# A change to a kernel

A Trainium2 kernel in Tile for eight cores. Each change is traced through the code before it is run; then its result is given, and at the end why.

## The inputs

From the reference program:

~~~python
kernel_name = 'mk_conv_preact_d2_conv_nhwc64_81653b'
_drawn_inputs = setup_float32
def setup_float32(seed: int = 0):
    np.random.seed(seed)
    _w = jnp.asarray
    def _rec_inputs():
        import jax
        import jax.numpy as jnp
        _gk = jax.random.key(0)
        x = -0.000125 + 0.9999 * jax.random.normal(jax.random.fold_in(_gk, 1), (8, 256, 256, 64), jnp.float32)
        return x
    x = _rec_inputs()
    def _L0_conv_setup():
        import jax, jax.numpy as jnp
        import numpy as np
        B, H, W, C = (8, 256, 256, 64)
        M1, M2 = (32, 32)
        SCALE = 1.0 / (C * C)
        def _compl_mul2d(inp, weights):
            return jnp.einsum('bxyi,ioxy->bxyo', inp, weights)
        key = jax.random.key(0)
        ku, k1, k2, k3, k4 = jax.random.split(key, 5)
        u = jax.random.normal(ku, (B, H, W, C), dtype=jnp.float32)
        wshape = (C, C, M1, M2)
        w_pos_r = SCALE * jax.random.normal(k1, wshape, dtype=jnp.float32)
        w_pos_i = SCALE * jax.random.normal(k2, wshape, dtype=jnp.float32)
        w_neg_r = SCALE * jax.random.normal(k3, wshape, dtype=jnp.float32)
        w_neg_i = SCALE * jax.random.normal(k4, wshape, dtype=jnp.float32)
        return {'u': u, 'w_pos_r': w_pos_r, 'w_pos_i': w_pos_i, 'w_neg_r': w_neg_r, 'w_neg_i': w_neg_i}
    _L0_conv_all = _L0_conv_setup()
    _L0_conv_in = {k: v for k, v in _L0_conv_all.items() if k in ('w_pos_r', 'w_pos_i', 'w_neg_r', 'w_neg_i', )}
    del _L0_conv_all
    def _L1_conv_setup():
        import jax, jax.numpy as jnp
        import numpy as np
        from jax import lax
        N, H, W, C_IN = (16, 112, 112, 64)
        C_OUT, KSIZE, STRIDE, PAD = (64, 3, 1, 1)
        key = jax.random.key(0)
        kx, kw = jax.random.split(key)
        x = jax.random.normal(kx, (N, H, W, C_IN), dtype=jnp.float32)
        fan_in = KSIZE * KSIZE * C_IN
        fan_out = KSIZE * KSIZE * C_OUT
        std = np.sqrt(2.0 / (fan_in + fan_out)).astype(np.float32)
        kernels = jax.random.normal(kw, (C_OUT, KSIZE, KSIZE, C_IN), dtype=jnp.float32) * std
        return {'x': x, 'kernels': kernels, 'mode': 0}
    _L1_conv_all = _L1_conv_setup()
    _L1_conv_in = {k: v for k, v in _L1_conv_all.items() if k in ('kernels', )}
    del _L1_conv_all
    return {
        "x": x,
        "L0_conv_w_pos_r": _L0_conv_in["w_pos_r"],
        "L0_conv_w_pos_i": _L0_conv_in["w_pos_i"],
        "L0_conv_w_neg_r": _L0_conv_in["w_neg_r"],
        "L0_conv_w_neg_i": _L0_conv_in["w_neg_i"],
        "L1_conv_kernels": _L1_conv_in["kernels"],
    }
def setup_float32(seed=0):
    import zlib
    import numpy as np
    out = dict(_drawn_inputs(seed))
    spreads = {}
    factors = {'L0_conv_w_pos_r': 64.0,
     'L0_conv_w_pos_i': 64.0,
     'L0_conv_w_neg_r': 64.0,
     'L0_conv_w_neg_i': 64.0}
    for name, (base, spread) in spreads.items():
        noise = np.random.default_rng([zlib.crc32(name.encode()), seed]).standard_normal(out[name].shape)
        drawn = base * np.exp(spread * noise) if base else spread * noise
        out[name] = jnp.asarray(drawn.astype(out[name].dtype))
    for name, factor in factors.items():
        out[name] = (out[name] * factor).astype(out[name].dtype)
    return out
def setup_inputs():
    return {k: jnp.asarray(v).astype(jnp.bfloat16) for k, v in setup_float32(0).items()}
~~~

## The kernel

This version passes the check below. Lines that stand in the diff are not repeated here, as marked.

~~~python
import numpy as np
import ml_dtypes
import concourse.bass as bass
from concourse import mybir
# ... lines 5 to 11 stand in the diff
ACT = mybir.ActivationFunctionType
ALU = mybir.AluOpType
EPS = 1e-5
N = 256
def input_shard_spec():
    ax = ("core_a", "core_b", "hbm")
    spec = {"x": (ax, None, None, None)}
    for k in ("pos_r", "pos_i", "neg_r", "neg_i"):
        spec["L0_conv_w_" + k] = (None, None, None, ax)
    return spec
def _constants():
    bf = ml_dtypes.bfloat16
    t = np.arange(N)
    th = 2 * np.pi / N
    cat = lambda *a: np.concatenate(a, axis=1)
    fh = np.zeros((N, 66))
    for k in range(33):
        fh[:, 2 * k] = np.cos(th * k * t)
        fh[:, 2 * k + 1] = np.sin(th * k * t)
    fh = fh.reshape(2, 128, 66).transpose(1, 0, 2).reshape(128, -1)
    kx = np.arange(32)
    wb = cat(np.cos(th * np.outer(t, kx)), np.sin(th * np.outer(t, kx)))
    wb = wb.reshape(2, 128, 64).transpose(1, 0, 2).reshape(128, -1)
    i64, z64 = np.eye(64), np.zeros((64, 64))
    perm = cat(np.eye(128), np.block([[z64, i64], [-i64, z64]]),
               np.block([[i64, z64], [z64, -i64]]), np.block([[z64, i64], [i64, z64]]))
    binv = np.zeros((64, 2, N))
    sb = np.zeros((N, 3, 64))
    vec = np.zeros((64, 2))
    for j in range(4):
        for R in range(8):
            k = 4 * R + j
            e = 1.0 if k == 0 else 2.0
            cs, sn = np.cos(th * k * t), np.sin(th * k * t)
            p = j * 16 + R * 2
            binv[p, 0], binv[p + 1, 0] = e * cs, -e * sn
            binv[p, 1], binv[p + 1, 1] = e * sn, e * cs
            sb[:, 0, p], sb[:, 0, p + 1] = cs, -sn
            sb[:, 1, p], sb[:, 1, p + 1] = -sn, -cs
            sb[:, 2, p], sb[:, 2, p + 1] = sn, cs
            sb[:, :, p:p + 2] *= 2 * e
            vec[p:p + 2, 0] = 0.5 if k == 0 else 2.0
    vec[0, 1], vec[1, 1] = 1.0, -1.0
    sb = sb.reshape(2, 128, 3, 64).transpose(1, 0, 2, 3).reshape(128, -1)
    ky = np.array([k if k < 32 else -(k - 31) for k in range(64)])
    hb = np.concatenate([np.cos(th * np.outer(ky, t)), -np.sin(th * np.outer(ky, t))], axis=0) / (N * N)
    vp = np.zeros((128, 9))
    for h in range(2):
        vp[64 * h:64 * h + 64, h] = 1.0
        vp[64 * h:64 * h + 64, 2 + h] = vec[:, 0]
        vp[64 * h:64 * h + 64, 4 + h] = vec[:, 1]
        vp[64 * h, 6 + h] = 1.0
    vp[:, 8] = 1.0
    cc = np.arange(128) % 64
    same = (cc[:, None] // 2 == cc[None, :] // 2).astype(np.float32)
# ... lines 67 to 93 stand in the diff
    with tc.sbuf_pool(name="sb", bufs=1) as sp, tc.psum_pool(name="ps", bufs=1) as pp:
        def at(off, shape, dt, nm):
            return sp.tile(shape, dt, name=nm, offset=off)
        def bank(i, shape, nm):
            return pp.tile(shape, F32, name=nm, offset=2048 * i)
        XS, YR, WR, RR, OS, RING, MN, CN = 0, 65536, 98304, 131072, 155648, 163840, 180480, 186624
        xs = at(XS, [128, 2, N, 64], BF, "xs")
        A = at(YR, [128, 2, 66, 64], BF, "A")
        xsrc = at(YR + 16896, [128, 2, 8, 4, 32], BF, "xsrc")
        C = at(YR + 20992, [128, 33, 2, 32], BF, "C")
        A0 = at(YR + 29440, [128, 2, 64], F32, "A0")
        part = at(RR, [128, 2, 7, 66], F32, "part")
# ... lines 106 to 114 stand in the diff
            t = at(o, shape, dt, nm)
            n = int(np.prod(shape[1:])) * (4 if dt == F32 else 2)
            o += (n + 31) // 32 * 32
            return t
# ... lines 119 to 125 stand in the diff
        small = const([128, 32], F32, "small")
# ... lines 127 to 147 stand in the diff
        def late_loads():
# ... lines 149 to 160 stand in the diff
        S.activation(out=sm(12), in_=sm(11), func=ACT.Sqrt)
        ENG3 = {mybir.EngineType.PE, mybir.EngineType.DVE, mybir.EngineType.Activation}
        order = tc.manual_schedule(engines=ENG3)
        order.__enter__()
        def warm(n, b, nc_=512):
            pd = bank(b, [128, 512], "pd")
            for _ in range(n):
                PE.matmul(pd[:, 0:nc_], lhsT=fht[:].rearrange("p a q -> p (a q)")[:, 0:128],
                          rhs=xs[:, 0, 0:8, :].rearrange("p w c -> p (w c)")[:, 0:nc_], start=True, stop=True)
        sqs = {}
        def square(wc, hc, pc, eng):
            sqs[wc, hc, pc] = at((RR + 8192 if hc else RING) + 2048 * pc, [128, 1024], BF, "sq")
            w0 = wc * 128 + pc * 16
            xv = xs[:, hc, w0:w0 + 16, :].rearrange("p w c -> p (w c)")
            o_ = sqs[wc, hc, pc][:]
            if eng is S:
                S.activation(out=o_, in_=xv, func=ACT.Square)
            else:
                eng.tensor_tensor(out=o_, in0=xv, in1=xv, op=ALU.mult)
        def gsums(wc, hc, pcs):
# ... lines 181 to 187 stand in the diff
                PE.matmul(pa[:, ci, :], lhsT=xs[:, hc, wc * 128:(wc + 1) * 128, c0 + ci], rhs=fht[:, hc, :],
                          start=(first and ci == 0), stop=not first, skip_group_check=True)
        def evac_a(pa, wc, c0, eng, part=None):
            nch = min(7, 64 - c0)
            dst = A[:, wc, :, c0:c0 + nch].rearrange("p q c -> p c q")
            if part is not None:
                V.tensor_tensor(out=dst, in0=pa[:, 0:nch, :], in1=part[:, 0:nch, :], op=ALU.add)
                V.tensor_tensor(out=A0[:, wc, c0:c0 + nch], in0=pa[:, 0:nch, 0], in1=part[:, 0:nch, 0], op=ALU.add)
                return
            copy = S.copy if eng is S else V.tensor_copy
            copy(out=dst, in_=pa[:, 0:nch, :])
            copy(out=A0[:, wc, c0:c0 + nch], in_=pa[:, 0:nch, 0])
        pd = bank(7, [48, 8], "pad")
        for _ in range(PAD):
            PE.matmul(pd[:], lhsT=onesb[:], rhs=onesb[:, 0:8], start=True, stop=True)
        gsum = bank(7, [128, 1], "gsum")[:]
        ng = 1
        pas = []
        for b in range(7):
            pas.append(bank(b, [128, 7, 66], "pa"))
            hdft(pas[b], 0, 0, 7 * b, True)
        for pc in range(8):
            square(0, 0, pc, (S, G, V, S, G, V, S, V)[pc])
        gsums(0, 0, (0, 2, 3, 5, 6, 7, 1, 4))
        for pc in (0, 1, 2, 4):
            square(0, 1, pc, (S, G, V, S, G, V, S, V)[pc])
        for b in range(7):
            hdft(pas[b], 0, 1, 7 * b, False)
            evac_a(pas[b], 0, 7 * b, (V, S)[b % 2])
        for b in range(7, 10):
            pa = bank(b - 7, [128, 7, 66], "pa")
            hdft(pa, 0, 0, 7 * b, True)
            hdft(pa, 0, 1, 7 * b, False)
            evac_a(pa, 0, 7 * b, (S, V, S)[b - 7])
        for pc in (3, 6, 5, 7):
            square(0, 1, pc, (S, G, V, S, G, V, G, V)[pc])
        gsums(0, 1, (0, 2, 1, 4, 3, 5, 7, 6))
        V.tensor_copy(out=sm(14), in_=gsum)
        for b in range(8, 10):
            pa = bank(b - 4, [128, 7, 66], "pa")
            hdft(pa, 1, 0, 7 * b, True)
            nch = min(7, 64 - 7 * b)
            (V.tensor_copy if b == 8 else S.copy)(out=part[:, b - 8, 0:nch, :], in_=pa[:, 0:nch, :])
        for pc in range(8):
            square(1, 0, pc, (S, G, V, S, G, V, V, V)[pc])
        pas = []
        for b in range(7):
            pas.append(bank((0, 1, 2, 3, 6, 4, 5)[b], [128, 7, 66], "pa"))
            hdft(pas[b], 1, 0, 7 * b, True)
        last = bank(7, [128, 512], "last")
        gsum = last[:, 464:512]
        pas.append(last[:, 0:462].rearrange("p (c q) -> p c q", c=7))
        hdft(pas[7], 1, 0, 49, True)
        for pc in range(4):
            square(1, 1, pc, (S, G, V, V)[pc])
        square(1, 1, 4, S)
# ... lines 244 to 253 stand in the diff
            evac_a(pa, 1, 7 * b, V, part[:, b - 8])
        V.memset(WT[1][:, 0, 0, 0:1], 0.0)
        load_w(nc.sync, 1, 0, 0, 64)
        load_w(nc.sync, 1, 1, 0, 32)
        pws = [bank((3, 4, 5, 6, 0)[g], [128, 8, 64], "pw") for g in range(5)]
        def wdft(g, wc):
            for ki in range(min(8, 33 - 8 * g)):
                k = 8 * g + ki
                PE.matmul(pws[g][:, ki, :], lhsT=A[:, wc, 2 * k:2 * k + 2, :].rearrange("p t c -> p (t c)"),
                          rhs=wb[:, wc, :], start=(wc == 0 and ki == 0), stop=(wc == 1), skip_group_check=True)
        def evac_c(g, eng):
            nk = min(8, 33 - 8 * g)
# ... lines 266 to 283 stand in the diff
        ex2, mean, sumx, r1, dc = sm(4), sm(5), sm(6), sm(9), sm(10)
        V.tensor_copy(out=sm(4, 3), in_=pst[:, 0:3])
# ... lines 286 to 297 stand in the diff
            sg, h = divmod(b, 2)
            k0 = 16 * h + sg
            pp_ = bank((1, 7, 3, 4)[b], [128, 16, 32], "pperm")
            for t in range(2):
                PE.matmul(pp_[:], lhsT=perm[:, 2 * sg + t], rhs=C[:, k0:k0 + 16, t, :], start=(t == 0), stop=(t == 1))
            dst = xsrc[:, sg, :, :, 16 * h:16 * h + 16].rearrange("p s l k -> p k s l")
            src = pp_[:].rearrange("p k (s l) -> p k s l", s=8)
            if b % 2:
                V.tensor_scalar(out=dst, in0=src, scalar1=r1, scalar2=None, op0=ALU.mult)
            else:
                S.activation(out=dst, in_=src, func=ACT.Copy, scale=r1)
            if b == 3:
                kp = at(RR + 22592, [64, 832], BF, "kp")
                for i in range(4):
                    G.memset(kp[:, 256 * i:256 * i + 64], 0.0)
                V.memset(WT[1][64:128, 32, 0, 0:1], 0.0)
                late_loads()
            if b == 1:
                V.tensor_copy(out=xsrc[0:64, 0, 0, 0, 0:1], in_=dc[0:64, :])
        with tc.collective(replica_groups=GROUPS, shared_outs=[xr[:, 0, 0], xr[:, 1, 0]], sems=2) as cc:
            tots = [cc.remote_dma_broadcast_einops(
                xr[:, sg, 0].rearrange("p s l k -> p s (l k)"), xsrc[:, sg].rearrange("p s l k -> p s (l k)"),
                remote_sem=cc.sems[sg], rearrange="R p S f -> S p R f") or 16 for sg in range(2)]
            for sg in range(2):
                cc.wait_inc(cc.sems[sg], tots[sg], acquire=[xr[:, sg, 0]])
        def spectrum(t, k0, nk, b, o0):
            for oh in range(2):
                for wc in range(2):
                    PE.matmul(b[64 * oh:64 * oh + 64, o0:o0 + 32 * nk], lhsT=sb[:, wc, t, :],
                              rhs=A[:, wc, 2 * k0 + t:2 * (k0 + nk - 1) + t + 1:2, 32 * oh:32 * oh + 32],
                              start=(wc == 0 and o0 == 0), stop=(wc == 1), tile_position=(0, 64 * oh),
                              skip_group_check=True)
        spec = [[bank(b, [128, 512], "spec") for b in p] for p in ((5, 6), (0, 2))]
        sp32 = bank(1, [128, 64], "spec")
        for h in range(2):
            for t in range(2):
                spectrum(t, 16 * h, 16, spec[h][t], 0)
        for t in range(2):
            spectrum(t, 32, 1, sp32, 32 * t)
        sn = at(RR + 20480, [128, 33, 32], BF, "sn")
        for h in range(2):
            S.copy(out=sn[:, 16 * h:16 * h + 16].rearrange("p k c -> p (k c)"), in_=spec[h][1][:])
        S.copy(out=sn[:, 32], in_=sp32[:, 32:64])
        def combine(sg, h, k0, k1, b):
            d0 = 32 * sg + 16 * h + k0 - sg
            dst = xhat[:, :, d0:d0 + k1 - k0].rearrange("p c k -> p k c")
            V.tensor_tensor(out=dst, in0=b[0][:, 32 * k0:32 * k1].rearrange("p (k c) -> p k c", c=32),
                            in1=sn[:, 16 * h + k0:16 * h + k1], op=(ALU.add, ALU.subtract)[sg])
        PE.matmul(bank(7, [128, 8], "w0")[:], lhsT=eye, rhs=WT[0][:, 0:64:8, 0, 0], start=True, stop=True)
        for sg in range(2):
            V.tensor_scalar(out=xr[0:64, sg, 1], in0=xr[64:128, sg, 0], scalar1=-1.0, scalar2=None, op0=ALU.mult)
            V.tensor_copy(out=xr[64:128, sg, 1], in_=xr[0:64, sg, 0])
        combine(0, 0, 0, 16, spec[0])
        combine(1, 0, 1, 16, spec[0])
        V.tensor_tensor(out=xhat[:, :, 63], in0=sp32[:, 0:32], in1=sn[:, 32], op=ALU.subtract)
        combine(0, 1, 0, 16, spec[1])
# ... lines 354 to 360 stand in the diff
                    f0 = (k // 32) * 2048 + (j % 2) * 32 + k % 32
# ... lines 362 to 388 stand in the diff
                        PE.matmul(py[oh][64 * ri:64 * ri + 64, ci, :], lhsT=ost[rows, c0 + ci, :],
# ... lines 390 to 402 stand in the diff
        prs = at(WR + 8192, [128, 32, 32], BF, "prs")
        pvs = at(WR + 20480, [128, 32], F32, "pvs")
        pvm = at(WR + 20608, [128, 32], F32, "pvm")
# ... lines 406 to 457 stand in the diff
                PE.matmul(pt[:, q, :], lhsT=yv, rhs=hb, start=(q == 0), stop=False, skip_group_check=True)
                for hc in range(2):
                    xv = xs[:, hc, 2 * jp:2 * jp + 2, :].rearrange("p w c -> p (w c)")
                    PE.matmul(pt[:, q, hc * 128:hc * 128 + 128], lhsT=xv, rhs=eye,
                              start=False, stop=True, skip_group_check=True)
            return pt
        def x1t_evac(u, jb, pt, eng):
            dst = ring[u % 8][:, 2 * jb:2 * jb + 2, 1:257]
            if eng is V:
                V.tensor_scalar(out=dst, in0=pt[:], scalar1=nm2, scalar2=None, op0=ALU.add)
            else:
                S.activation(out=dst, in_=pt[:], func=ACT.Identity, bias=nm2, scale=1.0)
        def make_half(h):
            x1t_evac(h // 2, h % 2, x1t_mm(h // 2, h % 2), S)
        def conv(w0, nw, hc, dst):
            nonlocal nconv
# ... lines 474 to 480 stand in the diff
            for n, (kh, j, a, b, off) in enumerate(todo):
                PE.matmul(pc[:, a:b + 1, :].rearrange("p w o -> p (w o)"),
                          lhsT=ring[(j // 4) % 8][:, j % 4, hc * 128 + kh:hc * 128 + kh + 128],
                          rhs=wconv[:, kh, off * 64:(off + b - a + 1) * 64],
                          start=(n == 0), stop=(n == len(todo) - 1), skip_group_check=True)
            V.tensor_tensor(out=dst, in0=pc[:], in1=bias[:].unsqueeze(1).broadcast_to([128, nw, 64]), op=ALU.add)
        mno = 0
        stores = []
        def send(cc, sem, rv, k, w0, nw, hc, mn):
            for arm in tc.SwitchCoreId([mybir.EngineType.Pool], n=NARM):
                rank = arm.logical % 8
                base = arm.logical - rank
                if rank == 0:
                    cc.wait_entry_barrier(synchronizes=[rv[:]])
                    tot = 0
                    for r in range(1, 8):
                        src = logical_to_physical_core_id(base + r, arm.node_id_4, trn_type="TRN2")
                        tot += bin(get_dma_mask_from_physical(src, arm.pa.phys)).count("1")
                    cc.wait_inc(sem, tot, acquire=[rv[:]])
                else:
                    dst = logical_to_physical_core_id(base, arm.node_id_4, trn_type="TRN2")
                    pa = PhysicalAddress.from_phys(dst, node_id=arm.node_id_4)
                    mask = get_dma_mask_from_physical(arm.pa.phys, dst)
                    cc.remote_dma(rv[:, rank - 1, :], mn[:].rearrange("p w o -> p (w o)"),
                                  remote_sem=sem, pid=pa.pnc, routing_id=pa.rid, dma_engine_mask=mask)
            hs, ws = slice(hc * 128, hc * 128 + 128), slice(w0, w0 + nw)
            nc.sync.dma_start(out=out[0, hs, ws, :], in_=mn[:], cond=(pid == 0))
            def store():
                nc.sync.dma_start(out=out[1:8, hs, ws, :].rearrange("b h w c -> h b (w c)"), in_=rv[:],
                                  cond=(pid == 0))
            stores.append(store)
            while len(stores) > (k < 12):
                stores.pop(0)()
# ... lines 514 to 544 stand in the diff
        order.__enter__()
# ... lines 546 to 552 stand in the diff
            nonlocal made, mno
            if mno + nw * 128 > 6144:
                mno = 0
            mn = at(MN + mno, [128, nw, 64], BF, "mn")
            mno += nw * 128
            for i in range(0, nw, 8):
                need = max((w + n) // 4 + 1 for w, n in flat[nconv:nconv + 2])
                while made < min(64, need):
                    while y_todo and y_todo[0][0] <= 4 * made:
                        make_y(*y_todo.pop(0))
                        y_at.pop(0)
                    make_half(made)
                    made += 1
                conv(w0 + i, min(8, nw), hc, mn[:, i:min(i + 8, nw), :])
                if y_at and nconv >= y_at[0]:
                    make_y(*y_todo.pop(0))
# ... lines 569 to 581 stand in the diff
~~~

## The check

Each version is built for the chip and then run in the instruction-level simulator with its race detector on. The run must end, and the outputs must be finite and agree with the reference within bounds. A version can fail by a data race, a semaphore race, a deadlock, NaN or inf, wrong values, a read of memory that it has not written, or a refusal by the build. The simulator fills memory that was never written with NaN and refuses most reads of bytes that still belong to an earlier tile. Tile gives a tile its slot at its first write; tiles of one tag take their slots in the order in which the code first writes them, while other ready work may be reordered; a deadlock over slots is found when the kernel is built. The race detector takes semaphore waits and drains, with what follows from them, as order. Queue order serves between TensorE's matmuls and transposes, except in the row-tile case below; on another engine it does not order a compute instruction's write after an earlier compute instruction's read, whatever the distance. It also counts as data races, when nothing orders them, two engines on one PSUM bank and 32-partition quadrant, reads included; two matmuls from different row tiles of one tiling mode into one bank and quadrant; and two Pool instructions in which different Q7 cores both read or both write the same 16 partitions, the cores being counted from each operand's start partition. A wait on an engine's compute instruction covers its earlier compute instructions. Most reads of SBUF or PSUM bytes last written under another tensor's name are refused, padding included.

## Change 1, to the kernel above

~~~diff
--- before.py
+++ after.py
@@ -5,7 +5,7 @@
 from concourse.libnrt import (PhysicalAddress, get_dma_mask_from_physical, logical_to_physical_core_id)
 from concourse.kernels.custom_comms.mesh import tile_mesh_alltoall_device
 NARM = 128
-PAD = 108
+PAD = 132
 GROUPS = [list(range(8))]
 BF = mybir.dt.bfloat16
 F32 = mybir.dt.float32
@@ -67,27 +67,19 @@
     gm2 = np.zeros((128, 256))
     for h in range(2):
         gm2[0:32, 128 * h:128 * h + 128] = same[32 * h:32 * h + 32, :] / (2.0 * N * N)
-    kb = cat(wb, perm, sb, hb, vp, gm2).astype(bf)
-    cc = np.arange(128) % 64
-    same = (cc[:, None] // 2 == cc[None, :] // 2).astype(np.float32)
-    kf = np.zeros((128, 128 + 128 + 64 + 32 + 128), np.float32)
-    kf[:, 0:128] = same / (2.0 * N * N)
-    kf[0:64, 128:256] = (np.arange(64)[:, None] == cc[None, :])
-    kf[0:64, 256:320] = np.eye(64)
     grp = (np.arange(16)[:, None] + 16 * np.arange(2)[None, :]).reshape(-1)
-    kf[:, 320:352] = (cc[:, None] // 2 == grp[None, :]) / float(N) ** 4
-    kf[:, 352:480] = 1.0
+    gsel = (cc[:, None] // 2 == grp[None, :]) / float(N) ** 4
+    kb = cat(wb, perm, sb, same / (2.0 * N * N), hb, vp, gm2, gsel).astype(bf)
     binv2 = np.concatenate([binv.reshape(64, -1)] * 2, axis=0)
-    return fh.astype(bf), kb, binv2.astype(bf), kf
+    return fh.astype(bf), kb, binv2.astype(bf)
 def kernel(tc, ins, outs):
     nc = tc.nc
     out = outs[0]
     pid = nc.sync.partition_id()
-    fh_np, kb_np, binv_np, kf_np = _constants()
+    fh_np, kb_np, binv_np = _constants()
     fh_d = nc.inline_tensor(fh_np, name="kfh")
     kb_d = nc.inline_tensor(kb_np, name="kb")
     binv_d = nc.inline_tensor(binv_np, name="kbinv")
-    kf_d = nc.inline_tensor(kf_np, name="kf")
     x_d = ins["x"]
     kern_d = ins["L1_conv_kernels"]
     V, S, G, PE = nc.vector, nc.scalar, nc.gpsimd, nc.tensor
@@ -106,9 +98,10 @@
         Y = at(YR, [128, N, 64], BF, "Y")
         WT = [at(WR + 16384 * i, [128, 64, 32, 4], BF, f"W{i}") for i in range(2)]
         xr = at(RR, [128, 2, 2, 8, 4, 32], BF, "xr")
-        osrc = at(RR + 8192, [128, 64, 64], BF, "osrc")
+        osrc = at(RR + 8192, [128, 2, 64, 32], BF, "osrc")
         xhat = at(RR + 16384, [128, 32, 64], BF, "xhat")
         ost = at(OS, [128, 32, 64], BF, "ost")
+        osta = at(MN, [128, 2, 32, 32], BF, "osta")
         o = CN
         def const(shape, dt, nm):
             nonlocal o
@@ -119,7 +112,8 @@
         fht = const([128, 2, 66], BF, "fht")
         kb = const([128, kb_np.shape[1]], BF, "kbt")
         binv = const([128, 2, N], BF, "binvt")
-        kf = const([128, kf_np.shape[1]], F32, "kft")
+        bnb = const([128, 2, 2, 32], BF, "bnb")
+        kf = const([128, 480], F32, "kft")
         wbase = const([128, 3, 256], BF, "wbase")
         wconv = const([128, 3, 256], BF, "wconv")
         bias = const([128, 64], F32, "bias")
@@ -127,21 +121,19 @@
         wb = kb[:, 0:128].rearrange("p (a f) -> p a f", a=2)
         perm = kb[:, 128:640].rearrange("p (t f) -> p t f", t=4)
         eye = perm[:, 0]
-        hb = kb[:, 1024:1280]
+        hb = kb[:, 1152:1408]
         sb = kb[:, 640:1024].rearrange("p (a t f) -> p a t f", a=2, t=3)
-        vhalf, vsq, vpp = (kb[:, 1280 + 2 * i:1312 + 2 * i] for i in range(3))
-        vdc = kb[:, 1286:1288]
+        vhalf, vsq, vpp = (kb[:, 1408 + 2 * i:1440 + 2 * i] for i in range(3))
+        vdc = kb[:, 1414:1416]
         gmat, dupm, eye64f = kf[:, 0:128], kf[0:64, 128:256], kf[0:64, 256:320]
         gsel, onesf = kf[:, 320:352], kf[:, 352:480]
-        gm2b = kb[0:32, 1289:1545].rearrange("p (h f) -> p h f", h=2)
+        gm2b = kb[0:32, 1417:1673].rearrange("p (h f) -> p h f", h=2)
         nc.scalar.dma_start(out=fht[:].rearrange("p a q -> p (a q)"), in_=fh_d[:, :])
-        nc.scalar.dma_start(out=kb[:, 0:128], in_=kb_d[:, 0:128])
         for wc, hc, w0, w1 in ((0, 0, 0, 128), (0, 1, 0, 128), (1, 0, 0, 128), (1, 1, 0, 64), (1, 1, 64, 96),
                                (1, 1, 96, 128)):
             nc.sync.dma_start(out=xs[:, hc, wc * 128 + w0:wc * 128 + w1, :],
                               in_=x_d[0, hc * 128:(hc + 1) * 128, wc * 128 + w0:wc * 128 + w1, :])
-        nc.sync.dma_start(out=kf[:], in_=kf_d[:, :])
-        nc.sync.dma_start(out=kb[:, 128:1024], in_=kb_d[:, 128:1024])
+        nc.sync.dma_start(out=kb[:, 0:1152], in_=kb_d[:, 0:1152])
         def load_w(eng, i, q, o0, o1):
             eng.dma_start(out=WT[i][64 * q:64 * q + 64, o0:o1],
                           in_=ins[f"L0_conv_w_{('pos', 'neg')[i]}_{'ri'[q]}"][:, o0:o1, :, :])
@@ -149,12 +141,14 @@
             load_w(nc.sync, 1, 1, 32, 64)
             nc.sync.dma_start(out=kp[:, 64:832].rearrange("o (a f) -> o a f", a=3)[:, :, 0:192],
                               in_=kern_d[:, :, :, :].rearrange("o a b i -> o a (b i)"))
-            nc.sync.dma_start(out=kb[:, 1024:], in_=kb_d[:, 1024:])
+            nc.sync.dma_start(out=kb[:, 1152:], in_=kb_d[:, 1152:])
             nc.sync.dma_start(out=binv[:].rearrange("p a f -> p (a f)"), in_=binv_d[:, :])
         load_w(nc.sync, 0, 0, 0, 64)
         load_w(nc.sync, 0, 1, 0, 64)
         onesb = const([128, 48], BF, "onesb")
         V.memset(onesb[:], 1.0)
+        G.memset(bnb[:], 0.0)
+        G.memset(onesf, 1.0)
         sm = lambda i, n=1: small[:, i:i + n]
         V.memset(sm(11), EPS)
         V.memset(small[64:128, 1:2], 0.0)
@@ -181,7 +175,7 @@
             for pc in pcs:
                 for q in range(8):
                     PE.matmul(gsum[:, 0:ng], lhsT=sqs[wc, hc, pc][:, q * 128:q * 128 + 128], rhs=onesb[:, 0:ng],
-                              start=((wc, hc, pc, q) == (0, 0, 0, 0)), stop=((hc, q) == (1, 7)),
+                              start=((wc, hc, pc, q) in ((0, 0, 0, 0), (1, 1, 4, 0))), stop=((hc, q) == (1, 7)),
                               skip_group_check=True)
         def hdft(pa, wc, hc, c0, first):
             for ci in range(min(7, 64 - c0)):
@@ -244,10 +238,21 @@
         square(1, 1, 5, V)
         square(1, 1, 6, V)
         square(1, 1, 7, S)
-        gsums(1, 0, (0, 2, 5, 1, 3, 6, 7))
+        gsums(1, 0, (0, 2, 5, 1, 3, 6, 7, 4))
+        V.tensor_scalar(out=sm(15), in0=gsum[:, 0:1], scalar1=sm(14), scalar2=None, op0=ALU.add)
+        for dst, src in ((gmat, kb[:, 1024:1152]), (dupm[:, 0:64], eye[0:64, 0:64]), (dupm[:, 64:128], eye[0:64, 0:64]),
+                         (eye64f, eye[0:64, 0:64])):
+            G.tensor_copy(out=dst, in_=src)
+        def add_squares(a, b, eng):
+            eng.tensor_tensor(out=sqs[1, 1, a][:], in0=sqs[1, 1, a][:], in1=sqs[1, 1, b][:], op=ALU.add)
+        add_squares(1, 0, G)
         for b in range(8):
             hdft(pas[b], 1, 1, 7 * b, False)
             evac_a(pas[b], 1, 7 * b, (V, S, S, V, S, S, V, S)[b])
+            if b == 0:
+                add_squares(2, 3, V)
+            if b == 3:
+                add_squares(6, 5, V)
         for b in range(8, 10):
             pa = bank((0, 1)[b - 8], [128, 7, 66], "pa")
             hdft(pa, 1, 1, 7 * b, True)
@@ -266,18 +271,20 @@
             (S.copy if eng is S else V.tensor_copy)(
                 out=C[:, 8 * g:8 * g + nk].rearrange("p k t f -> p (k t f)"),
                 in_=pws[g][:, 0:nk, :].rearrange("p k f -> p (k f)"))
-        gsums(1, 0, (4,))
+        gsum = bank(2, [128, 48], "gsum2")[:]
         ng = 48
-        gsums(1, 1, (0, 2, 3, 1, 4, 5))
-        psx = bank(2, [64, 1], "psx")
+        gsums(1, 1, (4, 7, 2, 1, 6))
+        V.tensor_scalar(out=sm(0), in0=gsum[:, 0:1], scalar1=sm(15), scalar2=None, op0=ALU.add)
+        wdft(0, 0)
+        wdft(0, 1)
+        psx = bank(1, [64, 1], "psx")
         for wc in range(2):
             PE.matmul(psx[:], lhsT=A0[:, wc, :], rhs=onesf[:, 0:1], start=(wc == 0), stop=(wc == 1))
         V.tensor_copy(out=small[0:64, 1:2], in_=psx[:])
-        gsums(1, 1, (6, 7))
-        V.tensor_scalar(out=sm(0), in0=gsum[:, 0:1], scalar1=sm(14), scalar2=None, op0=ALU.add)
-        wdft(0, 0)
-        wdft(0, 1)
         evac_c(0, S)
+        wdft(1, 0)
+        wdft(1, 1)
+        evac_c(1, V)
         pst = bank(2, [128, 3], "pst")
         PE.matmul(pst[:, 0:2], lhsT=gmat, rhs=sm(0, 2), start=True, stop=True, skip_group_check=True)
         PE.matmul(pst[:, 2:3], lhsT=dupm, rhs=small[0:64, 1:2], start=True, stop=True, skip_group_check=True)
@@ -286,12 +293,13 @@
         V.scalar_tensor_tensor(out=sm(7), in0=mean, scalar=mean, in1=ex2, op0=ALU.mult, op1=ALU.subtract,
                                reverse1=True)
         V.tensor_scalar(out=sm(7), in0=sm(7), scalar1=0.0, scalar2=EPS, op0=ALU.max, op1=ALU.add)
-        S.activation(out=sm(7), in_=sm(7), func=ACT.Sqrt)
-        for g in range(1, 5):
+        for g in range(2, 5):
             wdft(g, 0)
             wdft(g, 1)
             evac_c(g, (S, V, S, S, V)[g])
-        V.reciprocal(out=r1, in_=sm(7))
+            if g == 2:
+                S.activation(out=sm(7), in_=sm(7), func=ACT.Sqrt)
+                V.reciprocal(out=r1, in_=sm(7))
         V.scalar_tensor_tensor(out=dc, in0=mean, scalar=-float(N * N), in1=sumx, op0=ALU.mult, op1=ALU.add)
         V.tensor_tensor(out=dc, in0=dc, in1=r1, op=ALU.mult)
         for b in range(4):
@@ -354,7 +362,7 @@
         combine(1, 1, 0, 16, spec[1])
         xrv = xr[:].rearrange("p g q b l k -> p (g q b l k)")
         for g in range(8):
-            pm = bank((3, 4, 7, 5, 6, 1, 0, 2)[g], [128, 8, 64], "pm")
+            pm = bank((3, 4, 7, 6, 2, 5, 1, 0)[g], [128, 8, 64], "pm")
             for ki in range(8):
                 k = 8 * g + ki
                 for j in range(4):
@@ -362,27 +370,27 @@
                     PE.matmul(pm[32 * j:32 * j + 32, ki, :], lhsT=xrv[:, f0:f0 + 31 * 64 + 1:64],
                               rhs=WT[k // 32][:, :, k if k < 32 else 63 - k, j], start=True, stop=True,
                               tile_position=(0, 32 * j), skip_group_check=True)
-            dst = osrc[:, :, 8 * g:8 * g + 8].rearrange("p o k -> p k o")
-            if g in (3, 5, 6):
+            dst = osrc[:, g // 4, :, 8 * (g % 4):8 * (g % 4) + 8].rearrange("p o k -> p k o")
+            if g == 5:
                 V.tensor_copy(out=dst, in_=pm[:])
             else:
                 S.copy(out=dst, in_=pm[:])
-        warm(8, 6)
-        with tc.collective(replica_groups=GROUPS, shared_outs=[ost[:]], sems=1) as cc:
-            tot = 0
-            for oh in range(2):
-                for j in range(4):
-                    tot += cc.remote_dma_broadcast_einops(
-                        ost[64 * oh + 16 * j:64 * oh + 16 * j + 16].rearrange("p o k -> p (o k)"),
-                        osrc[32 * j + j // 2:32 * j + 31 + j // 2:2, 32 * oh:32 * oh + 32].rearrange("p o k -> p (o k)"),
-                        remote_sem=cc.sems[0], rearrange="R (q S) f -> S (R q) f", sizes={"q": 2}) or 16
-            cc.wait_inc(cc.sems[0], tot, acquire=[ost[:]])
-        def make_y(w0, nw, c0, b0=2, later=None, mid=None):
+        with tc.collective(replica_groups=GROUPS, shared_outs=[osta[:, 0], osta[:, 1]], sems=2) as cc:
+            for kh in range(2):
+                tot = 0
+                for oh in range(2):
+                    for jp in range(2):
+                        r0 = 64 * jp + jp
+                        tot += cc.remote_dma_broadcast_einops(
+                            osta[64 * oh + 32 * jp:64 * oh + 32 * jp + 32, kh].rearrange("p o k -> p (o k)"),
+                            osrc[r0:r0 + 63:2, kh, 32 * oh:32 * oh + 32].rearrange("p o k -> p (o k)"),
+                            remote_sem=cc.sems[kh], rearrange="R (j q S) f -> S (j R q) f",
+                            sizes={"j": 2, "q": 2}) or 16
+                cc.wait_inc(cc.sems[kh], tot, acquire=[osta[:, kh]])
+        def make_y(w0, nw, c0, b0=2):
             n = 512 // nw
             py = [bank(b0 + oh, [128, n, nw], "py") for oh in range(2)]
             for ci in range(n):
-                if mid == ci:
-                    warm(3, 6)
                 for ri in range(2):
                     for oh in range(2):
                         rows = slice(64 * oh, 64 * oh + 64)
@@ -390,13 +398,22 @@
                                   rhs=binv[rows, ri, w0:w0 + nw], start=True, stop=True,
                                   tile_position=(64 * oh, 64 * ri), skip_group_check=True)
             for oh in range(2):
-                def evac(wa=0, we=nw, eng=(V, S)[oh], oh=oh):
-                    dst = Y[:, w0 + wa:w0 + we, 32 * oh + c0:32 * oh + c0 + n].rearrange("p w c -> p c w")
-                    (S.copy if eng is S else V.tensor_copy)(out=dst, in_=py[oh][:, :, wa:we])
-                if later is None:
-                    evac()
-                else:
-                    later.append(evac)
+                dst = Y[:, w0:w0 + nw, 32 * oh + c0:32 * oh + c0 + n].rearrange("p w c -> p c w")
+                (S.copy if oh else V.tensor_copy)(out=dst, in_=py[oh][:])
+        def make_y0():
+            def evac(t, py, wa, we, eng):
+                dst = Y[:, wa:we, :].rearrange("p w (h c) -> p c h w", h=2)[:, 8 * t:8 * t + 8]
+                (S.copy if eng is S else V.tensor_copy)(out=dst, in_=py[:, :, :, wa:we])
+            ev = []
+            for t in range(4):
+                py = bank(2 + t, [128, 8, 2, 32], "py")
+                for ci in range(8):
+                    for ri in range(2):
+                        PE.matmul(py[64 * ri:64 * ri + 64, ci].rearrange("p h w -> p (h w)"), lhsT=ost[:, 8 * t + ci, :],
+                                  rhs=bnb[:, ri].rearrange("p h w -> p (h w)"), start=True, stop=True,
+                                  tile_position=(0, 64 * ri), skip_group_check=True)
+                ev.append(lambda wa, we, eng, t=t, py=py: evac(t, py, wa, we, eng))
+            return ev
         hl = at(WR + 20864, [32, 4], BF, "hl")
         crs = at(WR, [128, 32, 64], BF, "crs")
         sqo = at(WR + 4096, [128, 32, 64], BF, "sqo")
@@ -406,52 +423,58 @@
         mb = at(WR + 20736, [64, 128], F32, "mb")
         flat = lambda t: t[:].rearrange("p c k -> p (c k)")
         m2, nm2, r2 = sm(17), sm(18), sm(19)
-        NS = 20
-        G.tensor_tensor(out=sqo[:, NS:32], in0=ost[:, NS:32], in1=ost[:, NS:32], op=ALU.mult)
-        S.activation(out=sqo[:, 0:NS], in_=ost[:, 0:NS], func=ACT.Square)
+        V.tensor_copy(out=gsel, in_=kb[:, 1673:1705])
+        for h in range(2):
+            V.tensor_copy(out=bnb[64 * h:64 * h + 64, :, h, :], in_=binv[64 * h:64 * h + 64, :, 0:32])
         b7 = bank(7, [128, 128], "b7")
         pm2 = b7[:, 0:3]
-        PE.matmul(pm2[0:32, 0:2], lhsT=ost[:, :, 0], rhs=vdc, start=True, stop=True, skip_group_check=True)
-        V.tensor_tensor(out=crs[:, 0:16], in0=xhat[:, 0:16], in1=ost[:, 0:16], op=ALU.mult)
+        V.tensor_copy(out=ost[:, :, 0:32], in_=osta[:, 0])
+        V.tensor_tensor(out=crs[:, :, 0:32], in0=xhat[:, :, 0:32], in1=osta[:, 0], op=ALU.mult)
+        S.activation(out=sqo[:, :, 0:32], in_=osta[:, 0], func=ACT.Square)
+        V.scalar_tensor_tensor(out=prs[:, :, 0], in0=osta[:, 0, :, 0], scalar=0.5, in1=osta[:, 0, :, 0],
+                               op0=ALU.mult, op1=ALU.mult)
+        warm(3, 6)
+        PE.matmul(pm2[0:32, 0:2], lhsT=osta[:, 0, :, 0], rhs=vdc, start=True, stop=True, skip_group_check=True)
+        pts = [bank(1, [128, 2, 4, 64], "pt"), bank(0, [128, 1, 4, 64], "pt")]
+        for kh in range(3):
+            for off in range(4):
+                st = 256 * kh + 192 - 64 * off
+                PE.matmul(pts[kh // 2][:, kh % 2, off, :], lhsT=kp[:, st:st + 128], rhs=eye[0:64, 0:64],
+                          start=True, stop=True, skip_group_check=True)
+        for o0 in (0, 16):
+            V.tensor_copy(out=ost[:, o0:o0 + 16, 32:64], in_=osta[:, 1, o0:o0 + 16])
         V.tensor_copy(out=hl[:, 0:2], in_=pm2[0:32, 0:2])
-        V.tensor_tensor(out=crs[:, 16:32], in0=xhat[:, 16:32], in1=ost[:, 16:32], op=ALU.mult)
         V.tensor_tensor(out=hl[:, 2:4], in0=pm2[0:32, 0:2], in1=hl[:, 0:2], op=ALU.subtract)
-        V.tensor_tensor(out=prs[:, :, 1:32], in0=ost[:, :, 1:32], in1=ost[:, :, 32:63], op=ALU.mult)
-        V.scalar_tensor_tensor(out=prs[:, :, 0], in0=ost[:, :, 0], scalar=0.5, in1=ost[:, :, 0],
-                               op0=ALU.mult, op1=ALU.mult)
-        ev = []
-        make_y(0, 32, 0, 2, ev)
-        make_y(0, 32, 16, 4, ev, 12)
-        for w in (0, 16):
-            for e in ev[:2]:
-                e(w, w + 16, S)
-        for e in ev[2:]:
+        S.activation(out=sqo[:, :, 32:64], in_=osta[:, 1], func=ACT.Square)
+        V.tensor_tensor(out=crs[:, :, 32:64], in0=xhat[:, :, 32:64], in1=osta[:, 1], op=ALU.mult)
+        V.tensor_tensor(out=prs[:, :, 1:32], in0=osta[:, 0, :, 1:32], in1=osta[:, 1, :, 0:31], op=ALU.mult)
+        V.tensor_copy(out=wbase[:, 0:2, :].rearrange("p k f -> p (k f)"), in_=pts[0][:].rearrange("p k a b -> p (k a b)"))
+        V.tensor_copy(out=wbase[:, 2, :], in_=pts[1][:].rearrange("p k a b -> p (k a b)"))
+        ev = make_y0()
+        for e in ev:
             e(0, 16, S)
-        for n in range(4):
-            PE.matmul(pm2[:, 2:3], lhsT=gm2b[:, n % 2, :], rhs=hl[:, n:n + 1], start=(n == 0), stop=(n == 3),
-                      skip_group_check=True)
+        pv = bank(6, [128, 16, 32], "pv")
+        for t, v in ((crs, vhalf), (sqo, vsq), (prs, vpp)):
+            m = 64 if t is prs else 128
+            if t is prs:
+                for n in range(4):
+                    PE.matmul(pm2[:, 2:3], lhsT=gm2b[:, n % 2, :], rhs=hl[:, n:n + 1], start=(n == 0), stop=(n == 3),
+                              skip_group_check=True)
+            for j in range(16):
+                PE.matmul(pv[0:m, j, :], lhsT=flat(t)[:, m * j:m * j + m], rhs=v,
+                          start=(j == 0 and t is crs), stop=True, skip_group_check=True)
         V.tensor_tensor(out=m2, in0=mean, in1=pm2[:, 2:3], op=ALU.add)
         V.tensor_scalar(out=nm2, in0=m2, scalar1=-1.0, scalar2=None, op0=ALU.mult)
         V.scalar_tensor_tensor(out=sm(21), in0=m2, scalar=m2, in1=ex2, op0=ALU.mult, op1=ALU.subtract, reverse1=True)
         V.tensor_scalar(out=sm(21), in0=sm(21), scalar1=EPS, scalar2=None, op0=ALU.add)
         V.tensor_copy(out=mb[:], in_=m2[0:64, :].broadcast_to([64, 128]))
-        pv = bank(6, [128, 16, 32], "pv")
-        for j in range(16):
-            PE.matmul(pv[:, j, :], lhsT=flat(crs)[:, 128 * j:128 * j + 128], rhs=vhalf,
-                      start=(j == 0), stop=True, skip_group_check=True)
-        for j in range(16):
-            PE.matmul(pv[:, j, :], lhsT=flat(sqo)[:, 128 * j:128 * j + 128], rhs=vsq,
-                      start=False, stop=True, skip_group_check=True)
-        for j in range(16):
-            PE.matmul(pv[0:64, j, :], lhsT=flat(prs)[:, 64 * j:64 * j + 64], rhs=vpp,
-                      start=False, stop=True, skip_group_check=True)
         V.tensor_copy(out=pvs[:].rearrange("p (j h) -> p j h", h=2), in_=pv[:, :, 0:2])
         ring = [at(RING + 2080 * i, [128, 4, 258], BF, f"x1t{i}") for i in range(8)]
         for t in ring:
             G.memset(t[:, :, 0:1], 0.0)
             G.memset(t[:, :, 257:258], 0.0)
         def x1t_mm(u, jb):
-            pt = bank(jb if u else 2 + jb, [128, 2, N], "px1")
+            pt = bank(jb, [128, 2, N], "px1")
             for q in range(2):
                 jp = 4 * u + 2 * jb + q
                 yv = Y[:, 2 * jp:2 * jp + 2, :].rearrange("p w c -> p (w c)")
@@ -474,7 +497,7 @@
             pc = bank(4 + (nconv + 2) % 4, [128, nw, 64], "pc")
             nconv += 1
             todo = []
-            for kh in (1, 0, 2):
+            for kh in (0, 2, 1):
                 for j in range(max(0, w0 // 2 - 1), min(127, (w0 + nw) // 2) + 1):
                     a, b = max(w0, 2 * j - 1), min(w0 + nw - 1, 2 * j + 2)
                     todo.append((kh, j, a - w0, b - w0, a - (2 * j - 1)))
@@ -514,31 +537,23 @@
         steps = [(w0, 4, hc) for w0 in range(0, 16, 4) for hc in range(2)]
         steps += [(w0, 8, hc) for w0 in range(16, 256, 8) for hc in range(2)]
         pg, pb = b7[:, 32:64], b7[:, 64:128]
-        pts = [bank(1, [128, 2, 4, 64], "pt"), bank(0, [128, 1, 4, 64], "pt")]
-        for kh in range(3):
-            for off in range(4):
-                st = 256 * kh + 192 - 64 * off
-                PE.matmul(pts[kh // 2][:, kh % 2, off, :], lhsT=kp[:, st:st + 128], rhs=eye[0:64, 0:64],
-                          start=True, stop=True, skip_group_check=True)
-        S.copy(out=wbase[:, 0:2, :].rearrange("p k f -> p (k f)"), in_=pts[0][:].rearrange("p k a b -> p (k a b)"))
-        S.copy(out=wbase[:, 2, :], in_=pts[1][:].rearrange("p k a b -> p (k a b)"))
+        pt0 = x1t_mm(0, 0)
+        x1t_evac(0, 0, pt0, S)
         PE.matmul(pg, lhsT=onesf, rhs=pvs[:], start=True, stop=True, skip_group_check=True)
-        pt0 = x1t_mm(0, 0)
         V.scalar_tensor_tensor(out=pvm[:], in0=pg, scalar=1.0, in1=gsel, op0=ALU.mult, op1=ALU.mult,
                                accum_out=sm(20))
         V.tensor_scalar(out=sm(20), in0=sm(20), scalar1=sm(21), scalar2=EPS, op0=ALU.add, op1=ALU.max)
         S.activation(out=sm(22), in_=sm(20), func=ACT.Sqrt)
         V.reciprocal(out=r2, in_=sm(22))
-        x1t_evac(0, 0, pt0, S)
         pt1 = x1t_mm(0, 1)
         x1t_evac(0, 1, pt1, S)
         PE.matmul(pb, lhsT=mb[:], rhs=eye64f, start=True, stop=True, skip_group_check=True)
+        V.tensor_scalar(out=wconv[:, 0], in0=wbase[:, 0], scalar1=r2, scalar2=None, op0=ALU.mult)
         V.tensor_scalar(out=wconv[:, 1], in0=wbase[:, 1], scalar1=r2, scalar2=None, op0=ALU.mult)
+        V.tensor_scalar(out=wconv[:, 2], in0=wbase[:, 2], scalar1=r2, scalar2=None, op0=ALU.mult)
         V.tensor_tensor(out=wconv[:, 1, 64:192], in0=wconv[:, 1, 64:192], in1=eye, op=ALU.add)
-        V.tensor_scalar(out=wconv[:, 0], in0=wbase[:, 0], scalar1=r2, scalar2=None, op0=ALU.mult)
-        V.tensor_scalar(out=wconv[:, 2], in0=wbase[:, 2], scalar1=r2, scalar2=None, op0=ALU.mult)
         V.tensor_copy(out=bias[:], in_=pb)
-        for e in ev[2:]:
+        for e in ev:
             e(16, 32, S)
         order.__exit__(None, None, None)
         order = tc.manual_schedule(engines={mybir.EngineType.PE})
@@ -546,7 +561,7 @@
         made = 2
         y_todo = [(w0, 32, c0) for w0 in (32, 64, 96) for c0 in (0, 16)]
         y_todo += [(w0, 64, c0) for w0 in (128, 192) for c0 in range(0, 32, 8)]
-        y_at = [5, 6, 13, 14, 21, 22, 24, 26, 28, 30, 38, 40, 42, 44]
+        y_at = [8, 9, 15, 16, 23, 24, 26, 28, 30, 32, 42, 44, 46, 48]
         flat = [(w0 + i, min(8, nw)) for w0, nw, _ in steps for i in range(0, nw, 8)]
         nconv = 0
         def step(k, w0, nw, hc):
@@ -569,13 +584,17 @@
                     y_at.pop(0)
             return mn
         k = 0
+        mns = []
         for g, n in enumerate([8] + [4] * 15):
             f = steps[k][1] * 64
             rvs = [at(WR + 28672 * (1 - g % 2) + 14 * f * i, [128, 7, f], BF, "rv") for i in range(n)]
+            if g == 1:
+                G.tensor_copy(out=rvs[0][:, 0, 0:1], in_=mns[5][:, 0, 0:1])
             with tc.collective(replica_groups=GROUPS, shared_outs=[rv[:] for rv in rvs], sems=n,
                                alternate_barrier_sems=True, stream=f"s{g if g < 2 else 2 + g % 2}") as cc:
                 for i in range(n):
                     mn = step(k, *steps[k])
+                    mns.append(mn)
                     send(cc, cc.sems[i], rvs[i], k, *steps[k], mn)
                     k += 1
         order.__exit__(None, None, None)
~~~

### Trace

1. Inventory by hunk.
   - PAD goes from 108 to 132.
   - `_constants` drops `kf`; `same` and `gsel` move into `kb`.
   - `osrc` becomes [128,2,64,32], and `osta` is new at MN.
   - `bnb` is new, `kf` is no longer loaded, and the `kb` offsets shift.
   - The DMA splits change, with early memsets of `bnb` and `onesf`.
   - `gsums` gets a second start. sm(15), the G copies into `kf` and `add_squares` are new.
   - `gsum2` goes in bank 2 and `psx` in bank 1; the wdft order changes.
   - The `pm` bank order and the `osrc` slices change, and the second collective is split in two.
   - `make_y` loses its deferral and `make_y0` is new.
   - The statistics read `osta`; `pts`, `wbase` and `pv` are reordered.
   - px1 uses banks 0 and 1; the kh order, `y_at` and the tail order change.
   - A one-element G write into `rvs[0]` appears at g==1.

2. Offsets in `kb`: wb 0:128, perm 128:640, sb 640:1024, same 1024:1152, hb 1152:1408, vp (9) 1408:1417, gm2 1417:1673, gsel 1673:1705. The code uses 1152:1408, 1408+2i, 1414:1416, 1417:1673 and 1673:1705, so all agree. The constants 2^-17 and 2^-32 are exact in bf16. The two loads 0:1152 and 1152: cover the tile. `vpp` spans 1412:1444, running into gm2: loaded and finite, and only columns 0:2 of each j are read back.

3. Who writes each part of `kf`?
   - `onesf` (352:480) has `G.memset(onesf, 1.0)`.
   - `gmat` (0:128) has a G copy from `kb[:, 1024:1152]`.
   - `dupm` gets two 64-column eye copies, matching `arange(64) == cc`.
   - `eye64f` gets one copy.
   - `gsel` has `V.tensor_copy(out=gsel, in_=kb[:, 1673:1705])`.

   Each precedes its reader in program order, and Tile supplies the semaphores. All Pool operands here start at partition 0, so no two Q7 cores share partitions.

4. Space: from CN=186624 the consts are 288+3424+1024+256+1920+1536+1536+256+128+96 = 10464, ending at 197088, far below the roughly 208 KiB usable. `osta` takes 4096 of the 6144 bytes at MN. RING ends at 163840+8*2080=180480=MN, so nothing older lies there.

5. Does the sum of squares still count everything once? In bank 7, `hdft(pas[7], 1, 0, 49, True)` clears the bits before `gsums(1, 0, ...)`, so column 464 is overwritten first, then accumulated over all eight pieces. V reads it into sm(15) with sm(14) added. The group has no stop, but the Trainium skill's PSUM page says that the hardware allows a synchronised read of a partial sum, and the `part` copies in the passing kernel do the same, their matmuls too with `skip_group_check=True`. For (1,1): piece 1 takes 0, 2 takes 3, 6 takes 5; pieces 4,7,2,1,6 remain, so all eight count. The start falls on (1,1,4,0), the first matmul issued into bank 2. `sm(0) = gsum + sm(15)` completes the total. The bf16 adds round individual entries and average out.

6. Banks around it: `pas[2]` in bank 2 is evacuated before `gsum2`; `pst` enters bank 2 after V reads sm(0). `psx` enters bank 1 after b=9 is evacuated and is read before `pperm` b=0. pws[0] and pws[1] use banks 3 and 4. All five `evac_c` calls run: g=0, g=1, then 2 to 4. Tracked bank dependencies cover these.

7. `pm` banks (3,4,7,6,2,5,1,0): g=3 takes bank 6 (spec[0][1], read by the sn copy), g=4 takes bank 2 (spec[1][1], likewise), g=5 takes bank 5, read by combine. g=6 takes sp32's bank and g=7 spec[1][0]'s. All those reads stand earlier. Slice for g=0: `osrc[:,0,:,0:8]`; g=5: `[:,1,:,8:16]`; g=7: `[:,1,:,24:32]`. Every byte is written.

8. Does the broadcast mapping match the old one? Old row: source index q*8+S, destination 64oh+16j+2R+q. New: jp=0 takes rows 0,2..62; jp=1 takes 65..127, 32 each, split (j q S)=(2,2,8). Destination: 64oh+32jp+16j+2R+q, identical. Per receiver there are 8*2*2=32 rows per block, four blocks, 128 rows. The free size is 1024 on both sides.

9. For one R the destination partitions step by 16 (j) and 1 (q), two levels. Could that mis-address? The Trainium skill's DMA page warns that a non-leading dim stepping partitions goes wrong, unless walked through a DGE shape register or done by separate DMAs. How the einops helper issues it is not printed, so no fault can rest on it; the risk remains open.

10. Semaphores: `tot` resets per kh and each kh has its own semaphore. Sends of kh=1 come after the wait on `sems[0]`. Can that lock up? Every core sends kh=0 before waiting, and those sends need only g=0..3, so each wait can be met. Distinct semaphores keep the counts apart.

11. `make_y0`: `lhsT=ost[:, 8*t+ci, :]` has K=128, M=64; rhs is 64 columns; eight ci fill one bank. `bnb` is zeroed by G and filled per half by V from `binv`, so column block h sees only rows 64h..64h+63. Output (ci,h,w) lands at channel 32h+8t+ci, as before. The two matmuls use column tiles (0,0) and (0,64), not different row tiles. Both halves of `ost` are written before these reads. Each lambda binds `t` and `py`.

12. Statistics: `prs[:, :, 1:32]` from osta[0] columns 1:32 times osta[1] columns 0:31 equals the old 32:63. `crs` and `sqo` halves fill 64 columns. `pv` starts once, on crs j=0, and later groups accumulate as before. `mb` spans WR+20736..21248 and covers `hl` at 20864. The hl matmuls, inside the prs pass, precede the `mb` copy, so that closes.

13. Later banks: `pts` in banks 1 and 0 follow g=6 and g=7 evacuation, and are copied to `wbase` before px1 reuses 0 and 1. py occupies 2 to 5 until `e(16, 32, S)`, which precedes conv's first banks 6,7,4,5 and any `make_y` in 2 and 3. The early x1t halves use w 0..7, inside the first evacuated 0:16. `pg` stays in bank 7, after pm2 is read. `wconv` kh 0,1,2 are all scaled before conv, so order (0,2,1) keeps the sum. `y_at` has 14 entries for 14 `y_todo`, and `y_todo[0][0] <= 4 * made` still forces a block that is due before `make_half(made)`.

14. `osta` is overwritten by `mn`: its readers on V, S and PE all stand earlier, and both halves were acquired. At g==1, `mns[5]` sits at MN+2560; g=0 uses up to 4096 and the first 8-wide `mn` goes to 4096, so it is intact. `rvs[0]` is in `shared_outs`, which orders the G write before remote writers pass the entry barrier; the full remote write then replaces the element.

15. Weighing: no certain fault emerged. The riskiest new access is the remote write into `osta`, closed by `cc.wait_inc(cc.sems[kh], tot, acquire=[osta[:, kh]])`, with the two-level destination left to the helper. The forecast is a pass.

Verdict before the run: it passes the check (chance of passing: 80 in 100).

### Result

The version passed the check.

## Why change 1 passed

A near version deadlocked:

~~~text
concourse.bass_interp.DeadlockException: Deadlock detected!
Tile px1_1563 (needed by I-1564, InstMatmult from kernel.py::470) is waiting for a slot of tag 'offset=4096 bytes=2048 bufs=1 align_bytes=32' of pool 'ps' (bufs=1); all of that tag's slots are held by py_1391.
If the tiles on a line above must be live at the same time, raise bufs= for their tag or give some of them another tag.
If tiles on the same bytes must be live at the same time, give one of them other bytes, for example with offset= or a larger ring window.
Core 0, ins I-1565, InstMatmult from kernel.py::473 deadlocked waiting for instruction I-1564, InstMatmult from kernel.py::470 to start in instruction I-1565
[cut]
~~~

From that version to this one (the hunks that bear on the fault; 7 others are left out):

~~~diff
--- before.py
+++ after.py
@@ -430,15 +431,24 @@
         V.tensor_copy(out=ost[:, :, 0:32], in_=osta[:, 0])
         V.tensor_tensor(out=crs[:, :, 0:32], in0=xhat[:, :, 0:32], in1=osta[:, 0], op=ALU.mult)
-        V.tensor_tensor(out=sqo[:, :, 0:32], in0=osta[:, 0], in1=osta[:, 0], op=ALU.mult)
+        S.activation(out=sqo[:, :, 0:32], in_=osta[:, 0], func=ACT.Square)
         V.scalar_tensor_tensor(out=prs[:, :, 0], in0=osta[:, 0, :, 0], scalar=0.5, in1=osta[:, 0, :, 0],
                                op0=ALU.mult, op1=ALU.mult)
-        warm(8, 6)
+        warm(3, 6)
         PE.matmul(pm2[0:32, 0:2], lhsT=osta[:, 0, :, 0], rhs=vdc, start=True, stop=True, skip_group_check=True)
-        V.tensor_copy(out=ost[:, :, 32:64], in_=osta[:, 1])
+        pts = [bank(1, [128, 2, 4, 64], "pt"), bank(0, [128, 1, 4, 64], "pt")]
+        for kh in range(3):
+            for off in range(4):
+                st = 256 * kh + 192 - 64 * off
+                PE.matmul(pts[kh // 2][:, kh % 2, off, :], lhsT=kp[:, st:st + 128], rhs=eye[0:64, 0:64],
+                          start=True, stop=True, skip_group_check=True)
+        for o0 in (0, 16):
+            V.tensor_copy(out=ost[:, o0:o0 + 16, 32:64], in_=osta[:, 1, o0:o0 + 16])
+        V.tensor_copy(out=hl[:, 0:2], in_=pm2[0:32, 0:2])
+        V.tensor_tensor(out=hl[:, 2:4], in0=pm2[0:32, 0:2], in1=hl[:, 0:2], op=ALU.subtract)
         S.activation(out=sqo[:, :, 32:64], in_=osta[:, 1], func=ACT.Square)
         V.tensor_tensor(out=crs[:, :, 32:64], in0=xhat[:, :, 32:64], in1=osta[:, 1], op=ALU.mult)
         V.tensor_tensor(out=prs[:, :, 1:32], in0=osta[:, 0, :, 1:32], in1=osta[:, 1, :, 0:31], op=ALU.mult)
-        V.tensor_copy(out=hl[:, 0:2], in_=pm2[0:32, 0:2])
-        V.tensor_tensor(out=hl[:, 2:4], in0=pm2[0:32, 0:2], in1=hl[:, 0:2], op=ALU.subtract)
+        V.tensor_copy(out=wbase[:, 0:2, :].rearrange("p k f -> p (k f)"), in_=pts[0][:].rearrange("p k a b -> p (k a b)"))
+        V.tensor_copy(out=wbase[:, 2, :], in_=pts[1][:].rearrange("p k a b -> p (k a b)"))
         ev = make_y0()
         for e in ev:
@@ -464,5 +475,5 @@
             G.memset(t[:, :, 257:258], 0.0)
         def x1t_mm(u, jb):
-            pt = bank(jb if u else 2 + jb, [128, 2, N], "px1")
+            pt = bank(jb, [128, 2, N], "px1")
             for q in range(2):
                 jp = 4 * u + 2 * jb + q
@@ -527,14 +538,7 @@
         steps += [(w0, 8, hc) for w0 in range(16, 256, 8) for hc in range(2)]
         pg, pb = b7[:, 32:64], b7[:, 64:128]
-        pts = [bank(1, [128, 2, 4, 64], "pt"), bank(0, [128, 1, 4, 64], "pt")]
-        for kh in range(3):
-            for off in range(4):
-                st = 256 * kh + 192 - 64 * off
-                PE.matmul(pts[kh // 2][:, kh % 2, off, :], lhsT=kp[:, st:st + 128], rhs=eye[0:64, 0:64],
-                          start=True, stop=True, skip_group_check=True)
-        S.copy(out=wbase[:, 0:2, :].rearrange("p k f -> p (k f)"), in_=pts[0][:].rearrange("p k a b -> p (k a b)"))
-        S.copy(out=wbase[:, 2, :], in_=pts[1][:].rearrange("p k a b -> p (k a b)"))
+        pt0 = x1t_mm(0, 0)
+        x1t_evac(0, 0, pt0, S)
         PE.matmul(pg, lhsT=onesf, rhs=pvs[:], start=True, stop=True, skip_group_check=True)
-        pt0 = x1t_mm(0, 0)
         V.scalar_tensor_tensor(out=pvm[:], in0=pg, scalar=1.0, in1=gsel, op0=ALU.mult, op1=ALU.mult,
                                accum_out=sm(20))
@@ -542,12 +546,11 @@
         S.activation(out=sm(22), in_=sm(20), func=ACT.Sqrt)
         V.reciprocal(out=r2, in_=sm(22))
-        x1t_evac(0, 0, pt0, S)
         pt1 = x1t_mm(0, 1)
         x1t_evac(0, 1, pt1, S)
         PE.matmul(pb, lhsT=mb[:], rhs=eye64f, start=True, stop=True, skip_group_check=True)
+        V.tensor_scalar(out=wconv[:, 0], in0=wbase[:, 0], scalar1=r2, scalar2=None, op0=ALU.mult)
         V.tensor_scalar(out=wconv[:, 1], in0=wbase[:, 1], scalar1=r2, scalar2=None, op0=ALU.mult)
+        V.tensor_scalar(out=wconv[:, 2], in0=wbase[:, 2], scalar1=r2, scalar2=None, op0=ALU.mult)
         V.tensor_tensor(out=wconv[:, 1, 64:192], in0=wconv[:, 1, 64:192], in1=eye, op=ALU.add)
-        V.tensor_scalar(out=wconv[:, 0], in0=wbase[:, 0], scalar1=r2, scalar2=None, op0=ALU.mult)
-        V.tensor_scalar(out=wconv[:, 2], in0=wbase[:, 2], scalar1=r2, scalar2=None, op0=ALU.mult)
         V.tensor_copy(out=bias[:], in_=pb)
         for e in ev:
~~~

The weakest place is the deferred evacuation of `make_y0`. Its four `py` tiles sit in banks 2 to 5, and only columns 0:16 are copied early; `e(16, 32, S)` stands at the end of the block, behind `x1t_evac(0, 0, pt0, S)` and `x1t_evac(0, 1, pt1, S)` on the same engine, whose order `tc.manual_schedule(engines=ENG3)` fixes.

The near version had `pt = bank(jb if u else 2 + jb, ...)`, so `x1t_mm(0, 0)` asked for bank 2, offset 4096. The message names that offset, `px1_1563` and the holder `py_1391`. The px1 matmul needed `py` released; its last reader followed on S the evacuation that needs that matmul. That is a cycle, found while building.

`pt = bank(jb, ...)` breaks it. Banks 0 and 1 belonged to `pts`, whose V copies into `wbase` now stand before `make_y0()`, so nothing deferred holds them.

In the kernel before the change, `2 + jb` was safe because `ev[:2]`, banks 2 and 3, were evacuated for both 0:16 and 16:32 first; only banks 4 and 5 waited.

The rule, from the message: a bank cannot be taken by a new tile until the old tile's last reader has run, so that reader must not stand behind the new tile's reader on one fixed queue.

The trace in hindsight. Step 13 decided it: px1 in banks 0 and 1 after the `wbase` copies, with "py occupies 2 to 5 until" the late evacuation. It did not test px1's own bank against the S order as a cycle.

Step 10 is false: "Sends of kh=1 come after the wait on `sems[0]`". `cc.wait_inc` only declares a count and by default executes nothing; later accesses of `osta[:, 0]` wait, not the kh=1 sends. Its conclusion of no lock-up stands. Step 6 is false in one detail: V does not read sm(0) before `pst` enters bank 2; it reads `gsum` there and writes sm(0).

Step 9's doubt about the einops destination is settled for the simulator only; on a chip it is not run. Steps 9 and 14 rested on helper behaviour that is not printed.

To carry over. When an evacuation is deferred under a fixed engine order, list the banks its tiles still hold and check that no tile read earlier on that engine is given one of them.
